# A change to a kernel

A Trainium2 kernel in Tile. Each change is traced through the code before it is run; then its result is given, and at the end why.

## The inputs

From the reference program:

~~~python
kernel_name = 'mk_seq_postln_d4_jaxref_r4_6b13e6'
~~~

The reference program's inputs, by name, type and shape:

~~~text
L0_attn_x: float32 [2, 1024, 1024]
L0_attn_Wqk_w: float32 [256, 1024]
L0_attn_Wqk_b: float32 [256]
L0_attn_Wv_w: float32 [128, 1024]
L0_attn_Wv_b: float32 [128]
L0_attn_Wo_w: float32 [1024, 128]
L0_attn_Wo_b: float32 [1024]
L0_ffn_up: float32 [16, 64, 256]
L0_ffn_down: float32 [16, 256, 64]
L0_ffn_perm: int32 [1024]
L1_attn_conv_w: float32 [3, 1024, 768]
L1_attn_conv_b: float32 [768]
L1_attn_wq: float32 [256, 16, 64]
L1_attn_bq: float32 [16, 64]
L1_attn_wk: float32 [256, 16, 64]
L1_attn_bk: float32 [16, 64]
L1_attn_wv: float32 [256, 16, 64]
L1_attn_bv: float32 [16, 64]
L1_attn_wo: float32 [16, 64, 256]
L1_attn_bo: float32 [256]
L1_attn_proj_w: float32 [256, 1024]
L1_attn_proj_b: float32 [1024]
L1_ffn_weight: float32 [1024, 1024]
L1_ffn_bias: float32 [1024]
L1_ffn_gate_w: float32 [8, 1024]
L1_ffn_in_channel_scale: float32 [8, 1024]
L1_ffn_out_channel_scale: float32 [8, 1024]
L2_attn_in_proj_w: float32 [1024, 4096]
L2_attn_conv_w: float32 [2048, 4]
L2_attn_conv_b: float32 [2048]
L2_attn_x_proj_w: float32 [96, 2048]
L2_attn_dt_proj_w: float32 [2048, 64]
L2_attn_dt_bias: float32 [2048]
L2_attn_A_log: float32 [2048, 16]
L2_attn_D_param: float32 [2048]
L2_attn_out_proj_w: float32 [1024, 2048]
L2_attn_dt_ln_w: float32 [64]
L2_attn_B_ln_w: float32 [16]
L2_attn_C_ln_w: float32 [16]
L2_ffn_w_packed: int32 [1024, 512]
L2_ffn_w_scales: float32 [1024, 8]
L2_ffn_perm: int32 [1024]
L2_ffn_bias: float32 [1024]
L3_attn_Wqkv: float32 [1024, 768]
L3_attn_bqkv: float32 [768]
L3_attn_Wo: float32 [256, 1024]
L3_attn_bo: float32 [1024]
L3_ffn_base_W: float32 [1024, 1024]
L3_ffn_base_b: float32 [1024]
L3_ffn_router_W: float32 [15, 1024]
L3_ffn_router_b: float32 [15]
L3_ffn_A: float32 [8, 16, 1024]
L3_ffn_B: float32 [8, 1024, 16]
L3_ffn_expert_map: int32 [15]
~~~

## The kernel

This version passes the check below. Parts that the changes do not touch are left out, as marked.

~~~python
import math
from contextlib import ExitStack
import concourse.bass as bass
import concourse.tile as tile
from concourse import mybir
from concourse.masks import make_identity
F = mybir.dt.float32
I = mybir.dt.int32
R = mybir.dt.float32r
AF = mybir.ActivationFunctionType
ALU = mybir.AluOpType
AX = mybir.AxisListType
PSUM = bass.MemoryType.PSUM
DRAM = bass.MemoryType.DRAM
P = 128
B = 2
S = 1024
D = 1024
NT = S // P
KD = D // P
HALF = 512
WB = 8
class Net:
    def __init__(self, ctx, tc, ins, out):
        self.tc, self.nc, self.i, self.out = tc, tc.nc, ins, out
        nc = self.nc
        self.const = ctx.enter_context(tc.tile_pool(name="const", bufs=1))
        self.wp = ctx.enter_context(tc.tile_pool(name="wp", bufs=WB))
        self.bp = ctx.enter_context(tc.tile_pool(name="bp", bufs=2))
        self.sp = ctx.enter_context(tc.tile_pool(name="sp", bufs=3))
        self.pp = ctx.enter_context(tc.tile_pool(name="pp", bufs=8, space=PSUM))
        self.dp = ctx.enter_context(tc.tile_pool(name="dp", bufs=1, space=DRAM))
# ... lines 33 to 35 left out
        self.x = c.tile([P, NT, D], F, name="x")
        self.xT = c.tile([P, KD, S + 2], F, name="xT")
        nc.gpsimd.memset(self.xT[:, :, 0:1], 0.0)
        nc.gpsimd.memset(self.xT[:, :, S + 1 : S + 2], 0.0)
        self.ident = c.tile([P, P], F, name="ident")
        make_identity(nc, self.ident)
        self.eps5 = c.tile([P, 1], F, name="eps5")
        nc.gpsimd.memset(self.eps5, 1e-5)
        self.eps6 = c.tile([P, 1], F, name="eps6")
        nc.gpsimd.memset(self.eps6, 1e-6)
        self.one = c.tile([P, 1], F, name="one")
        nc.gpsimd.memset(self.one, 1.0)
        self.sel = c.tile([P, 4, 32], F, name="sel")
        nc.sync.dma_start(self.sel, self.i["l2_sel"])
    def nm(self, s):
        self.count += 1
        return f"{s}_{self.count}"
    def ps(self):
        return self.pp.tile([P, HALF], F, tag="ps", name=self.nm("ps"))
    def small(self, shape, tag, dtype=F):
        return self.sp.tile(shape, dtype, tag=tag, name=self.nm(tag))
    def w(self, src=None, rows=P):
        t = self.wp.tile([P, 1024], F, tag="w", name=self.nm("w"))
        if src is not None:
            n = src.shape[-1]
            self.nc.sync.dma_start(t[:rows, :n], src)
        return t
    def param(self, pool, name, shape, dtype=F):
        t = pool.tile(shape, dtype, name=self.nm(name))
        self.nc.sync.dma_start(t, self.i[name])
        return t
    def row(self, name):
        t = self.bp.tile([P, D], F, tag="row", name=self.nm("row"))
        self.nc.sync.dma_start(t, self.i[name].partition_broadcast(P))
        return t
    def evac(self, out, in_):
        self.evacs += 1
        if self.evacs % 2:
            self.nc.vector.tensor_copy(out, in_)
        else:
            self.nc.scalar.copy(out, in_)
    def mm(self, out, pairs):
        n = len(pairs)
        for j, (lhsT, rhs) in enumerate(pairs):
            self.nc.tensor.matmul(out, lhsT, rhs, start=j == 0, stop=j == n - 1)
    def xcols(self, k, t0, n):
        return self.xT[:, k, 1 + t0 : 1 + t0 + n]
    def load_x(self, b):
        for tt in range(NT):
            self.nc.sync.dma_start(self.x[:, tt, :], self.i["x"][b, tt * P : (tt + 1) * P, :])
            self.to_xT(tt)
    def to_xT(self, tt):
        nc = self.nc
        for g in range(2):
            p = self.ps()
            for j in range(4):
                k = 4 * g + j
                nc.tensor.transpose(p[:, j * P : (j + 1) * P], self.x[:, tt, k * P : (k + 1) * P], self.ident)
            self.evac(
                self.xT[:, 4 * g : 4 * g + 4, 1 + tt * P : 1 + (tt + 1) * P],
                p.rearrange("p (k t) -> p k t", k=4),
            )
    def add_row(self, row):
        for tt in range(NT):
            self.nc.gpsimd.tensor_tensor(self.x[:, tt, :], self.x[:, tt, :], row, ALU.add)
    def add_x(self, tt, half, p):
        xs = self.x[:, tt, half * HALF : (half + 1) * HALF]
        self.nc.vector.tensor_tensor(xs, xs, p, ALU.add)
    def ln(self, tt):
        nc = self.nc
        st = self.small([P, 2, 6], "st")
        for h in range(2):
            nc.vector.bn_stats(st[:, h, :], self.x[:, tt, h * HALF : (h + 1) * HALF])
        mv = self.small([P, 2], "mv")
        nc.vector.bn_aggr(mv, st.rearrange("p a b -> p (a b)"))
        sd = self.small([P, 1], "sd")
        nc.scalar.activation(sd, mv[:, 1:2], AF.Sqrt, bias=self.eps5)
        rs = self.small([P, 1], "rs")
        nc.vector.reciprocal(rs, sd)
        nc.vector.tensor_scalar(self.x[:, tt, :], self.x[:, tt, :], mv[:, 0:1], rs, ALU.subtract, ALU.mult)
    def softmax_rows(self, t, shape, tag):
        nc = self.nc
        p, a, n = shape
        m = self.small([p, a], tag + "m")
        nc.vector.tensor_reduce(m, t, AX.X, ALU.max)
        nc.vector.tensor_tensor(t, t, m.unsqueeze(2).to_broadcast(shape), ALU.subtract)
        nc.scalar.activation(t, t, AF.Exp)
        s = self.small([p, a], tag + "s")
        nc.vector.tensor_reduce(s, t, AX.X, ALU.add)
        r = self.small([p, a], tag + "r")
        nc.vector.reciprocal(r, s)
        nc.vector.tensor_tensor(t, t, r.unsqueeze(2).to_broadcast(shape), ALU.mult)
    def l0_attn(self, b):
# ... lines 129 to 131 left out
        row = self.row("l0_bo")
        self.add_row(row)
        with self.tc.tile_pool(name=self.nm("l0a"), bufs=1) as lp, self.tc.tile_pool(name=self.nm("l0pt"), bufs=2) as ptp:
            bias = self.param(lp, "l0_bqkv", [P, 3])
            qT = lp.tile([P, 2, S], F, name=self.nm("qT"))
            kT = lp.tile([P, 2, S], F, name=self.nm("kT"))
            v = lp.tile([P, NT, 8, 32], F, name=self.nm("v"))
            ao = lp.tile([P, NT, P], F, name=self.nm("ao"))
# ... lines 140 to 143 left out
            nmax = [lp.tile([P, P], F, name=self.nm("nmax")) for _ in range(4)]
            for t in nmax:
                nc.gpsimd.memset(t, 0.0)
            for th in range(2):
                ts = slice(th * HALF, (th + 1) * HALF)
                for s, dst in ((0, qT), (1, kT), (2, v)):
# ... lines 150 to 153 left out
                    st = ptp.tile([P, HALF], F, tag="st", bufs=4, name=self.nm("st"))
# ... lines 155 to 166 left out
            for th in range(2):
# ... lines 168 to 191 left out
                for g in range(2):
                    po = self.ps()
                    for kt in range(NT):
# ... lines 195 to 204 left out
                        pt = ptp.tile([P, 4, HALF], F, tag="pt", bufs=3, name=self.nm("pt"))
# ... lines 206 to 215 left out
                    oT = ptp.tile([P, HALF], F, tag="oT", name=self.nm("oT"))
# ... lines 217 to 223 left out
                    on = ptp.tile([P, 16, 16], F, tag="on", name=self.nm("on"))
# ... lines 225 to 236 left out
                for tt in range(4 * th, 4 * th + 4):
                    p = self.ps()
                    nc.tensor.transpose(p[:, :P], ao[:, tt, :], self.ident)
                    aoT = ptp.tile([P, P], F, tag="aoT", name=self.nm("aoT"))
# ... lines 241 to 247 left out
    def l0_ffn(self, b):
# ... lines 249 to 251 left out
        xd = self.dp.tile([D, S], F, name=self.nm("xd"))
        yd = self.dp.tile([D, S], F, name=self.nm("yd"))
        with self.tc.tile_pool(name=self.nm("l0f"), bufs=1) as lp, self.tc.tile_pool(name=self.nm("l0g"), bufs=2) as gp:
# ... lines 255 to 257 left out
            for j in range(KD):
                t = lp.tile([P, S], F, tag="t", bufs=9, name=self.nm("t"))
# ... lines 260 to 262 left out
                o = gp.tile([P, S], F, tag="o", name=self.nm("o"))
                for th in range(2):
                    po = self.ps()
                    gl = gp.tile([P, 2, 2, HALF], F, tag="g", bufs=3, name=self.nm("g"))
# ... lines 267 to 297 left out
            for k in range(KD):
                t = lp.tile([P, S], F, tag="t", bufs=9, name=self.nm("t"))
# ... lines 300 to 311 left out
    def l1_attn(self, b):
        nc, i = self.nc, self.i
        row = self.row("l1_projb")
        self.add_row(row)
        with self.tc.tile_pool(name=self.nm("l1a"), bufs=1) as lp, self.tc.tile_pool(name=self.nm("l1s"), bufs=2) as spool:
# ... lines 317 to 320 left out
            mask = lp.tile([P, P], F, name=self.nm("mask"))
# ... lines 322 to 326 left out
            qkv = lp.tile([P, 6, S], F, name=self.nm("qkv"))
# ... lines 328 to 342 left out
            for th in range(2):
                ts = slice(th * HALF, (th + 1) * HALF)
                qh = lp.tile([P, 8, HALF], F, tag="qh", name=self.nm("qh"))
                kh = lp.tile([P, 8, HALF], F, tag="kh", name=self.nm("kh"))
                vh = lp.tile([P, 4, D], F, tag="vh", name=self.nm("vh"))
# ... lines 348 to 392 left out
                o2 = spool.tile([P, 2, HALF], F, tag="o2", bufs=1, name=self.nm("o2"))
# ... lines 394 to 417 left out
    def l1_softmax(self, p, mask, spool):
        nc = self.nc
        s = spool.tile([P, 4, P], F, tag="s", bufs=4, name=self.nm("s"))
# ... lines 421 to 423 left out
        nm = self.small([P, 4], "l1m")
        nc.vector.tensor_reduce(nm, s, AX.X, ALU.max, negate=True)
# ... lines 426 to 436 left out
        pt = spool.tile([P, HALF], F, tag="pt", bufs=4, name=self.nm("pt"))
        nc.vector.tensor_copy(pt, p)
        return pt
    def l1_ffn(self, b):
        nc, i = self.nc, self.i
        row = self.row("l1_fb")
        self.add_row(row)
        with self.tc.tile_pool(name=self.nm("l1f"), bufs=1) as lp, self.tc.tile_pool(name=self.nm("l1t"), bufs=2) as tp:
# ... lines 445 to 447 left out
            ws = lp.tile([P, KD, D], R, name=self.nm("ws"))
# ... lines 449 to 454 left out
            rt = lp.tile([P, NT, 8], F, name=self.nm("rt"))
            nc.vector.tensor_copy(rt, p[:, :64].rearrange("p (t e) -> p t e", e=8))
            self.softmax_rows(rt, [P, NT, 8], "l1f")
            rT = lp.tile([8, S], F, name=self.nm("rT"))
# ... lines 459 to 463 left out
            for th in range(2):
                hi = lp.tile([P, KD, HALF], R, tag="hi", name=self.nm("hi"))
                lo = lp.tile([P, KD, HALF], R, tag="lo", name=self.nm("lo"))
# ... lines 467 to 475 left out
                for q in range(4):
                    tt = 4 * th + q
                    for nh in range(2):
# ... lines 479 to 481 left out
                        os = tp.tile([P, HALF], F, tag="os", name=self.nm("os"))
                        nc.scalar.copy(os, p)
                        p = self.ps()
                        self.mm(
                            p, [(t[:, k, q * P : (q + 1) * P], ws[:, k, ns]) for k in range(KD) for t in (hi, lo)]
                        )
                        nc.vector.tensor_tensor(os, os, p, ALU.mult)
                        self.add_x(tt, nh, os)
                    self.ln(tt)
                    self.to_xT(tt)
    def l2_attn(self, b):
        nc, i = self.nc, self.i
        NCH, N, NR = 16, 16, 64
        NF = NR + 2 * N
        with (
            self.tc.tile_pool(name=self.nm("l2a"), bufs=1) as lp,
            self.tc.tile_pool(name=self.nm("l2q"), bufs=3) as qp,
            self.tc.tile_pool(name=self.nm("l2t"), bufs=2) as tp,
        ):
            cw = self.param(lp, "l2_convw", [P, NCH, 4])
            cb = self.param(lp, "l2_convb", [P, NCH])
            dtb = self.param(lp, "l2_dtb", [P, NCH])
            dpar = self.param(lp, "l2_D", [P, NCH])
            A = self.param(lp, "l2_Alog", [P, NCH * N])
            nc.scalar.activation(A, A, AF.Exp)
            nc.vector.tensor_scalar(A, A, -1.0, None, ALU.mult)
            lnw = lp.tile([P, NF], F, name=self.nm("lnw"))
            nc.sync.dma_start(lnw, i["l2_lnw"].partition_broadcast(P))
            wx = lp.tile([P, NCH * NF], F, name=self.nm("wx"))
            for j in range(2):
                nc.sync.dma_start(wx[:, j * 8 * NF : (j + 1) * 8 * NF], i["l2_xp"][j])
            wd = [self.w(i["l2_dtw"][j], NR) for j in range(2)]
            hist = lp.tile([P, NCH, 3], F, name=self.nm("hist"))
            nc.gpsimd.memset(hist, 0.0)
            hst = lp.tile([P, NCH * N], F, name=self.nm("hst"))
            def tmp(tag, bufs=2, n=HALF):
                return tp.tile([P, n], F, tag=tag, bufs=bufs, name=self.nm(tag))
            def dram(tag, n=HALF):
                return [self.dp.tile([P, n], F, name=self.nm(tag)) for _ in range(NCH)]
            xcd, szd, ddd, yd = [[dram(t, n) for _ in range(2)] for t, n in
                                 (("xcd", HALF), ("szd", HALF), ("ddd", 2 * HALF), ("yd", HALF))]
            px = {}
            def l2_in(u, c):
                u0 = u * HALF
                w = self.w(i["l2_in"][c])
                p = self.ps()
                self.mm(p, [(w[:, k * P : (k + 1) * P], self.xcols(k, u0, HALF)) for k in range(KD)])
                xp = tmp("xp", n=HALF + 3)
                nc.gpsimd.tensor_copy(xp[:, 0:3], hist[:, c, :])
                nc.scalar.copy(xp[:, 3:], p)
                nc.gpsimd.tensor_copy(hist[:, c, :], xp[:, HALF:])
                w = self.w(i["l2_in"][16 + c])
                p = self.ps()
                self.mm(p, [(w[:, k * P : (k + 1) * P], self.xcols(k, u0, HALF)) for k in range(KD)])
                acc = tmp("xo")
                nc.scalar.activation(acc, xp[:, 0:HALF], AF.Identity, scale=cw[:, c, 0:1], bias=cb[:, c : c + 1])
                for k in range(1, 4):
                    nc.vector.scalar_tensor_tensor(
                        acc, xp[:, k : k + HALF], cw[:, c, k : k + 1], acc, ALU.mult, ALU.add
                    )
                nc.scalar.activation(acc, acc, AF.Silu)
                nc.sync.dma_start(xcd[u][c][:], acc)
                sz = tmp("zo")
                nc.scalar.activation(sz, p, AF.Silu)
                nc.sync.dma_start(szd[u][c][:], sz)
                if c == 0:
                    px[u] = self.ps()
                nc.tensor.matmul(
                    px[u][:NF, :], wx[:, c * NF : (c + 1) * NF], acc, start=c == 0, stop=c == NCH - 1
                )
            def l2_norm(u):
                raw = tmp("xo")
                nc.scalar.copy(raw[:NF, :], px[u][:NF, :])
                p = self.ps()
                for tt in range(4):
                    nc.tensor.transpose(
                        p[:, tt * NF : (tt + 1) * NF], raw[:NF, tt * P : (tt + 1) * P], self.ident[:NF, :NF]
                    )
                pT = self.ps()
                pn = tmp("pn", 1, 4 * NF)
                nc.scalar.activation(pn, p[:, : 4 * NF], AF.Square)
                ss = self.small([P, 4, 3], "ss")
                parts = ((0, NR), (NR, N), (NR + N, N))
                pnv, pv = [t.rearrange("p (t f) -> p t f", f=NF) for t in (pn, p[:, : 4 * NF])]
                for j, (lo, n) in enumerate(parts):
                    nc.vector.tensor_reduce(ss[:, :, j], pnv[:, :, lo : lo + n], AX.X, ALU.add)
                nc.scalar.activation(ss[:, :, 0:1], ss[:, :, 0:1], AF.Sqrt, bias=self.eps6, scale=1.0 / NR)
                nc.scalar.activation(ss[:, :, 1:3], ss[:, :, 1:3], AF.Sqrt, bias=self.eps6, scale=1.0 / N)
                rr = self.small([P, 4, 3], "rr")
                nc.vector.reciprocal(rr, ss)
                for tt in range(4):
                    for j, (lo, n) in enumerate(parts):
                        nc.vector.scalar_tensor_tensor(
                            pnv[:, tt, lo : lo + n], pv[:, tt, lo : lo + n], rr[:, tt, j : j + 1],
                            lnw[:, lo : lo + n], ALU.mult, ALU.mult,
                        )
                    nc.tensor.transpose(pT[:NF, tt * P : (tt + 1) * P], pnv[:, tt, :], self.ident)
                dbc = tp.tile([NF, HALF], F, tag="dbc", bufs=1, name=self.nm("dbc"))
                nc.vector.tensor_copy(dbc, pT[:NF, :])
                bcd = self.dp.tile([2 * N, HALF], F, name=self.nm("bcd"))
                nc.sync.dma_start(bcd[:], dbc[NR:NF, :])
                br, cr = tmp("br", 1), tmp("cr", 1)
                for t, r0 in ((br, 0), (cr, N)):
                    nc.sync.dma_start(t, bcd[r0 : r0 + N, :].unsqueeze(1).to_broadcast([N, 8, HALF]))
                return dbc, br, cr
            def l2_dt(u, c, dbc):
                p = self.ps()
                nc.tensor.matmul(
                    p, wd[c // 8][:NR, (c % 8) * P : (c % 8 + 1) * P], dbc[0:NR, :], start=True, stop=True
                )
                xc = tmp("xi")
                nc.sync.dma_start(xc, xcd[u][c][:])
                e, one, lg = tmp("e", 1), tmp("one", 1), tmp("lg", 1)
                dd = tmp("dd", n=2 * HALF)
                dt, dtx = dd[:, 0:HALF], dd[:, HALF:]
                nc.scalar.activation(e, p, AF.Abs, bias=dtb[:, c : c + 1])
                nc.scalar.activation(e, e, AF.Exp, scale=-1.0)
                nc.vector.tensor_scalar(dt, p, dtb[:, c : c + 1], 0.0, ALU.add, ALU.max)
                nc.scalar.activation(one, e, AF.Identity, bias=self.one)
                nc.scalar.activation(lg, one, AF.Ln)
                nc.vector.scalar_tensor_tensor(e, one, 1.0, e, ALU.subtract, ALU.subtract)
                nc.gpsimd.tensor_tensor(lg, lg, e, ALU.subtract)
                nc.gpsimd.tensor_tensor(dt, dt, lg, ALU.add)
                nc.gpsimd.tensor_tensor(dtx, dt, xc, ALU.mult)
                nc.sync.dma_start(ddd[u][c][:], dd)
            def l2_scan(u, c, br, cr):
                xc, sz = tmp("xs"), tmp("zs")
                nc.sync.dma_start(xc, xcd[u][c][:])
                nc.sync.dma_start(sz, szd[u][c][:])
                py = self.ps()
                rows = ddd[u][c].rearrange("(j q d) t -> q d j t", j=4, q=4)
                for q in range(4):
                    dt = qp.tile([P, 4, HALF], F, tag="dt", bufs=2, name=self.nm("dt"))
                    h = qp.tile([P, 4, HALF], F, tag="h", name=self.nm("h"))
                    for t, t0 in ((dt, 0), (h, HALF)):
                        for j in range(4):
                            nc.sync.dma_start(
                                t[:, j], rows[q][:, j, t0 : t0 + HALF].unsqueeze(0).to_broadcast([N, 8, HALF])
                            )
                    nc.gpsimd.tensor_tensor(h, h, br.unsqueeze(1).to_broadcast([P, 4, HALF]), ALU.mult)
                    g0 = c * 16 + 4 * q
                    for j in range(4):
                        dA = self.ps()
                        nc.scalar.activation(dA, dt[:, j, :], AF.Exp, scale=A[:, g0 + j : g0 + j + 1])
                        nc.vector.tensor_tensor_scan(
                            h[:, j, :], dA, h[:, j, :], hst[:, g0 + j : g0 + j + 1] if u else 0.0, ALU.mult, ALU.add
                        )
                    if u == 0:
                        nc.scalar.copy(hst[:, g0 : g0 + 4], h[:, :, HALF - 1])
                    nc.vector.tensor_tensor(h, h, cr.unsqueeze(1).to_broadcast([P, 4, HALF]), ALU.mult)
                    for j in range(4):
                        r = slice(32 * j, 32 * j + 32)
                        nc.tensor.matmul(py[r, :], self.sel[:, q, :], h[:, j, :], start=q == 0, stop=q == 3)
                nc.vector.scalar_tensor_tensor(xc, xc, dpar[:, c : c + 1], py, ALU.mult, ALU.add)
                nc.vector.tensor_tensor(xc, xc, sz, ALU.mult)
                nc.sync.dma_start(yd[u][c][:], xc)
            def l2_out(u):
                for nh in range(2):
                    acc = [self.ps() for _ in range(4)]
                    for c2 in range(NCH // 2):
                        w = self.w(i["l2_out"][nh, c2])
                        y = self.w()
                        for cc in range(2):
                            nc.sync.dma_start(y[:, cc * HALF : (cc + 1) * HALF], yd[u][2 * c2 + cc][:])
                        for cc in range(2):
                            c = 2 * c2 + cc
                            for tt in range(4):
                                nc.tensor.matmul(
                                    acc[tt],
                                    y[:, cc * HALF + tt * P : cc * HALF + (tt + 1) * P],
                                    w[:, cc * HALF : (cc + 1) * HALF],
                                    start=c == 0,
                                    stop=c == NCH - 1,
                                )
                    for tt in range(4):
                        self.add_x(4 * u + tt, nh, acc[tt])
                for tt in range(4):
                    self.ln(4 * u + tt)
                    self.to_xT(4 * u + tt)
            for c in range(NCH):
                l2_in(0, c)
            nbc = l2_norm(0)
            for u in range(2):
                dbc, br, cr = nbc
                l2_dt(u, 0, dbc)
                for c in range(NCH):
                    if c < NCH - 1:
                        l2_dt(u, c + 1, dbc)
                    l2_scan(u, c, br, cr)
                    if u == 0:
                        l2_in(1, c)
                if u == 0:
                    nbc = l2_norm(1)
                l2_out(u)
    def l2_dequant(self):
        nc, i = self.nc, self.i
        self.wq = self.dp.tile([D, D], F, name="wq")
        with self.tc.tile_pool(name="deq", bufs=1) as lp:
            idx = self.param(lp, "l2_perm", [P, 4, 2], I)
            for c in range(4):
                sc = self.w()
                for g in range(2):
                    nc.sync.dma_start(
                        sc[64 * g : 64 * g + 64, :], i["l2_scales"][2 * c + g].partition_broadcast(64)
                    )
                pk = lp.tile([P, D], I, tag="pk", name=self.nm("pk"))
                nc.sync.dma_start(pk, i["l2_packed"][c * P : (c + 1) * P, :])
                for s in range(2):
                    q = lp.tile([P, D], I, tag="q", name=self.nm("q"))
                    if s == 0:
                        nc.vector.tensor_scalar(q, pk, 15, None, ALU.bitwise_and)
                    else:
                        nc.vector.tensor_scalar(q, pk, 4, 15, ALU.logical_shift_right, ALU.bitwise_and)
                    f = self.w()
                    nc.vector.scalar_tensor_tensor(f, q, 8.0, sc, ALU.subtract, ALU.mult)
                    nc.gpsimd.indirect_dma_start(
                        out=self.wq[:],
                        out_offset=bass.IndirectOffsetOnAxis(ap=idx[:, c, s : s + 1], axis=0),
                        in_=f,
                        in_offset=None,
                    )
    def l2_ffn(self, b):
        row = self.row("l2_fb")
        self.add_row(row)
        wt = [self.w(self.wq[k * P : (k + 1) * P, :]) for k in range(KD)]
        for tt in range(NT):
            for nh in range(2):
                p = self.ps()
                self.mm(p, [(self.xcols(k, tt * P, P), wt[k][:, nh * HALF : (nh + 1) * HALF]) for k in range(KD)])
                self.add_x(tt, nh, p)
            self.ln(tt)
            self.to_xT(tt)
    def l3_attn(self, b):
        nc, i = self.nc, self.i
        row = self.row("l3_bo")
        self.add_row(row)
        wt = [self.w(i["l3_wqkv"][k]) for k in range(KD)]
        with self.tc.tile_pool(name=self.nm("l3a"), bufs=1) as lp, self.tc.tile_pool(name=self.nm("l3p"), bufs=2) as tp:
            bqk = self.param(lp, "l3_bqk", [P, 4])
            bv = lp.tile([P, 256], F, name=self.nm("bv"))
            nc.sync.dma_start(bv, i["l3_bv"].partition_broadcast(P))
            qk = lp.tile([P, 4, S], F, name=self.nm("qk"))
            v = lp.tile([P, NT, 256], F, name=self.nm("v"))
# ... lines 725 to 738 left out
            for th in range(2):
                pt = lp.tile([P, NT, HALF], F, tag="pt", bufs=2, name=self.nm("pt"))
                rinv = lp.tile([P, 4], F, tag="rinv", bufs=2, name=self.nm("rinv"))
                for q in range(4):
# ... lines 743 to 756 left out
                    pr = tp.tile([P, S], F, tag="pr", name=self.nm("pr"))
# ... lines 758 to 772 left out
                oT = tp.tile([P, 2, HALF], F, tag="oT", bufs=1, name=self.nm("oT"))
# ... lines 774 to 789 left out
    def l3_ffn(self, b):
        nc, i = self.nc, self.i
        NR = 15
        row = self.row("l3_fb")
        self.add_row(row)
        with self.tc.tile_pool(name=self.nm("l3f"), bufs=1) as lp:
            rw = self.param(lp, "l3_rw", [P, KD, NR])
            rb = lp.tile([P, NR], F, name=self.nm("rb"))
            nc.sync.dma_start(rb, i["l3_rb"].partition_broadcast(P))
            mp = self.param(lp, "l3_map", [NR, 1], I)
            mf = lp.tile([NR, 1], F, name=self.nm("mf"))
            nc.vector.tensor_copy(mf, mp)
            ei = lp.tile([NR, 8, 16], I, name=self.nm("ei"))
            nc.gpsimd.iota(ei, pattern=[[1, 8], [0, 16]], base=0, channel_multiplier=0)
            oh = lp.tile([NR, P], F, name=self.nm("oh"))
            nc.vector.tensor_copy(oh, ei.rearrange("p a b -> p (a b)"))
            nc.vector.tensor_scalar(oh, oh, mf, None, ALU.is_equal)
            before = lp.tile([P, NR, NR], F, name=self.nm("before"))
# ... lines 808 to 815 left out
            pr = lp.tile([P, NT, NR], F, name=self.nm("pr"))
# ... lines 817 to 826 left out
            gt = lp.tile(sh, F, name=self.nm("gt"))
            eq = lp.tile(sh, F, name=self.nm("eq"))
# ... lines 829 to 833 left out
            rank = lp.tile([P, NT, NR], F, name=self.nm("rank"))
            nc.vector.tensor_reduce(rank, gt, AX.X, ALU.add)
            nc.vector.scalar_tensor_tensor(pr, rank, 7.5, pr, ALU.is_lt, ALU.mult)
            prT = lp.tile([NR, S], F, name=self.nm("prT"))
# ... lines 838 to 843 left out
            hT = lp.tile([P, S], F, name=self.nm("hT"))
# ... lines 845 to 854 left out
            for tt in range(NT):
# ... lines 856 to 865 left out
                nc.sync.dma_start(self.out[b, tt * P : (tt + 1) * P, :], self.x[:, tt, :])
def net_kernel(tc, ins, out):
    with ExitStack() as ctx:
        net = Net(ctx, tc, ins, out)
# ... lines 870 to 879 left out
def layouts(g):
    import numpy as np
    c = np.ascontiguousarray
    def rows(w, per):
        k, n = w.shape
        return c(w.reshape(k // (per * P), per, P, n).transpose(0, 2, 1, 3).reshape(-1, P, per * n))
    def cols(v):
        return c(v.reshape(-1, P).T)
    o = {"x": c(g("L0_attn_x"))}
    w = g("L0_attn_Wqk_w").reshape(P, 2, D)
    bias = g("L0_attn_Wqk_b").reshape(P, 2)
# ... lines 891 to 898 left out
    cw = g("L1_attn_conv_w").reshape(3, KD, P, 6, P)
# ... lines 900 to 911 left out
    o["l1_fb"] = c(g("L1_ffn_bias"))
    o["l1_gate"] = rows(g("L1_ffn_gate_w").T, 8)[0].reshape(P, KD, 8)
    o["l1_ics"] = c(g("L1_ffn_in_channel_scale"))
    o["l1_ocs"] = c(g("L1_ffn_out_channel_scale"))
    w = g("L2_attn_in_proj_w").reshape(KD, P, 32, P)
    o["l2_in"] = c(w.transpose(2, 1, 0, 3).reshape(32, P, 1024))
    o["l2_convw"] = c(g("L2_attn_conv_w").reshape(16, P, 4).transpose(1, 0, 2))
    o["l2_convb"] = cols(g("L2_attn_conv_b"))
    o["l2_xp"] = rows(g("L2_attn_x_proj_w").T, 8)
    o["l2_dtw"] = c(g("L2_attn_dt_proj_w").T.reshape(64, 2, 1024).transpose(1, 0, 2))
    o["l2_dtb"] = cols(g("L2_attn_dt_bias"))
    o["l2_Alog"] = c(g("L2_attn_A_log").reshape(16, 4, 4, 8, 16).transpose(4, 3, 0, 2, 1).reshape(P, 256))
    eye = np.eye(32, dtype=np.float32).reshape(4, 8, 32)
    o["l2_sel"] = c(np.tile(eye.transpose(1, 0, 2), (16, 1, 1)))
    o["l2_D"] = cols(g("L2_attn_D_param"))
    w = g("L2_attn_out_proj_w").T.reshape(8, 2, P, 2, HALF)
    o["l2_out"] = c(w.transpose(3, 0, 2, 1, 4).reshape(2, 8, P, 1024))
    o["l2_lnw"] = np.concatenate([g("L2_attn_dt_ln_w"), g("L2_attn_B_ln_w"), g("L2_attn_C_ln_w")])
    o["l2_packed"] = c(g("L2_ffn_w_packed").T)
    o["l2_scales"] = c(g("L2_ffn_w_scales").T)
    o["l2_perm"] = c(g("L2_ffn_perm").reshape(4, P, 2).transpose(1, 0, 2))
    o["l2_fb"] = c(g("L2_ffn_bias"))
    o["l3_wqkv"] = rows(g("L3_attn_Wqkv"), 1)
    o["l3_bqk"] = cols(g("L3_attn_bqkv")[:512])
    o["l3_bv"] = c(g("L3_attn_bqkv")[512:])
    o["l3_wo"] = rows(g("L3_attn_Wo"), 1)
    o["l3_bo"] = c(g("L3_attn_bo"))
    o["l3_fw"] = rows(g("L3_ffn_base_W").T, 1)
# ... lines 940 to 946 left out
def kernel(**inputs):
# ... lines 948 to 952 left out
    ins = {
        name: nc.dram_tensor(name, a.shape, mybir.dt.from_np(a.dtype), kind="ExternalInput").ap()
        for name, a in arrays.items()
    }
    out = nc.dram_tensor("out", (B, S, D), F, kind="ExternalOutput").ap()
# ... lines 958 to 962 left out
~~~

## The check

Each version is built for the chip and then run in the instruction-level simulator with its race detector on. The run must end, and the outputs must be finite and agree with the reference within bounds. A version can fail by a data race, a semaphore race, a deadlock, NaN or inf, wrong values, a read of memory that it has not written, or a refusal by the build. The simulator fills memory that was never written with NaN and refuses most reads of bytes that still belong to an earlier tile. Tile gives a tile its slot at its first write; tiles of one tag take their slots in the order in which the code first writes them, while other ready work may be reordered; a deadlock over slots is found when the kernel is built.

## Change 1, to the kernel above

~~~diff
--- before.py
+++ after.py
@@ -493,6 +493,7 @@
         nc, i = self.nc, self.i
         NCH, N, NR = 16, 16, 64
         NF = NR + 2 * N
+        SL = 8 * NCH
         with (
             self.tc.tile_pool(name=self.nm("l2a"), bufs=1) as lp,
             self.tc.tile_pool(name=self.nm("l2q"), bufs=3) as qp,
@@ -511,44 +512,57 @@
             for j in range(2):
                 nc.sync.dma_start(wx[:, j * 8 * NF : (j + 1) * 8 * NF], i["l2_xp"][j])
             wd = [self.w(i["l2_dtw"][j], NR) for j in range(2)]
+            w = self.w(i["l2_rep"])
+            rep = lp.tile([P, 8, P], R, name=self.nm("rep"))
+            nc.scalar.copy(rep.rearrange("p g n -> p (g n)"), w)
             hist = lp.tile([P, NCH, 3], F, name=self.nm("hist"))
             nc.gpsimd.memset(hist, 0.0)
             hst = lp.tile([P, NCH * N], F, name=self.nm("hst"))
             def tmp(tag, bufs=2, n=HALF):
                 return tp.tile([P, n], F, tag=tag, bufs=bufs, name=self.nm(tag))
-            def dram(tag, n=HALF):
-                return [self.dp.tile([P, n], F, name=self.nm(tag)) for _ in range(NCH)]
-            xcd, szd, ddd, yd = [[dram(t, n) for _ in range(2)] for t, n in
-                                 (("xcd", HALF), ("szd", HALF), ("ddd", 2 * HALF), ("yd", HALF))]
-            px = {}
-            def l2_in(u, c):
-                u0 = u * HALF
-                w = self.w(i["l2_in"][c])
-                p = self.ps()
-                self.mm(p, [(w[:, k * P : (k + 1) * P], self.xcols(k, u0, HALF)) for k in range(KD)])
+            def dram(tag, shape, dtype=F):
+                return [[self.dp.tile(shape, dtype, name=self.nm(tag)) for _ in range(NCH)] for _ in range(2)]
+            xcd, szd, yd = [dram(t, [P, HALF]) for t in ("xcd", "szd", "yd")]
+            dxd = dram("dxd", [32, 4, HALF])
+            hld = dram("hld", [P, 2, HALF])
+            px, norms, hl, hs, dA, py = {}, {}, {}, {}, {}, {}
+            late = {}
+            def at(k, f, *args):
+                late.setdefault(k, []).append((f, args))
+            def l2_x(u, c, p):
                 xp = tmp("xp", n=HALF + 3)
-                nc.gpsimd.tensor_copy(xp[:, 0:3], hist[:, c, :])
+                nc.scalar.copy(xp[:, 0:3], hist[:, c, :])
                 nc.scalar.copy(xp[:, 3:], p)
-                nc.gpsimd.tensor_copy(hist[:, c, :], xp[:, HALF:])
-                w = self.w(i["l2_in"][16 + c])
-                p = self.ps()
-                self.mm(p, [(w[:, k * P : (k + 1) * P], self.xcols(k, u0, HALF)) for k in range(KD)])
+                nc.scalar.copy(hist[:, c, :], xp[:, HALF:])
+                nc.scalar.activation(p, xp[:, 0:HALF], AF.Identity, scale=cw[:, c, 0:1], bias=cb[:, c : c + 1])
+                return xp
+            def l2_taps(c, p, xp):
+                for k in range(1, 4):
+                    nc.vector.scalar_tensor_tensor(p, xp[:, k : k + HALF], cw[:, c, k : k + 1], p, ALU.mult, ALU.add)
+            def l2_silu(u, c, p, zo):
                 acc = tmp("xo")
-                nc.scalar.activation(acc, xp[:, 0:HALF], AF.Identity, scale=cw[:, c, 0:1], bias=cb[:, c : c + 1])
-                for k in range(1, 4):
-                    nc.vector.scalar_tensor_tensor(
-                        acc, xp[:, k : k + HALF], cw[:, c, k : k + 1], acc, ALU.mult, ALU.add
-                    )
-                nc.scalar.activation(acc, acc, AF.Silu)
+                nc.scalar.activation(acc, p, AF.Silu)
+                nc.scalar.activation(zo, zo, AF.Silu)
                 nc.sync.dma_start(xcd[u][c][:], acc)
-                sz = tmp("zo")
-                nc.scalar.activation(sz, p, AF.Silu)
-                nc.sync.dma_start(szd[u][c][:], sz)
+                nc.sync.dma_start(szd[u][c][:], zo)
+                return acc
+            def l2_px(u, c, acc):
                 if c == 0:
                     px[u] = self.ps()
                 nc.tensor.matmul(
                     px[u][:NF, :], wx[:, c * NF : (c + 1) * NF], acc, start=c == 0, stop=c == NCH - 1
                 )
+            def l2_in(u, c):
+                u0 = u * HALF
+                pz, p = self.ps(), self.ps()
+                for t, m in ((pz, 16), (p, 0)):
+                    w = self.w(i["l2_in"][m + c])
+                    self.mm(t, [(w[:, k * P : (k + 1) * P], self.xcols(k, u0, HALF)) for k in range(KD)])
+                xp = l2_x(u, c, p)
+                zo = tmp("zo")
+                nc.scalar.copy(zo, pz)
+                l2_taps(c, p, xp)
+                l2_px(u, c, l2_silu(u, c, p, zo))
             def l2_norm(u):
                 raw = tmp("xo")
                 nc.scalar.copy(raw[:NF, :], px[u][:NF, :])
@@ -557,7 +571,6 @@
                     nc.tensor.transpose(
                         p[:, tt * NF : (tt + 1) * NF], raw[:NF, tt * P : (tt + 1) * P], self.ident[:NF, :NF]
                     )
-                pT = self.ps()
                 pn = tmp("pn", 1, 4 * NF)
                 nc.scalar.activation(pn, p[:, : 4 * NF], AF.Square)
                 ss = self.small([P, 4, 3], "ss")
@@ -567,6 +580,7 @@
                     nc.vector.tensor_reduce(ss[:, :, j], pnv[:, :, lo : lo + n], AX.X, ALU.add)
                 nc.scalar.activation(ss[:, :, 0:1], ss[:, :, 0:1], AF.Sqrt, bias=self.eps6, scale=1.0 / NR)
                 nc.scalar.activation(ss[:, :, 1:3], ss[:, :, 1:3], AF.Sqrt, bias=self.eps6, scale=1.0 / N)
+                nc.scalar.preload_act_table_set("natural_log_exp_and_others")
                 rr = self.small([P, 4, 3], "rr")
                 nc.vector.reciprocal(rr, ss)
                 for tt in range(4):
@@ -575,67 +589,252 @@
                             pnv[:, tt, lo : lo + n], pv[:, tt, lo : lo + n], rr[:, tt, j : j + 1],
                             lnw[:, lo : lo + n], ALU.mult, ALU.mult,
                         )
+                pT = self.ps()
+                for tt in range(4):
                     nc.tensor.transpose(pT[:NF, tt * P : (tt + 1) * P], pnv[:, tt, :], self.ident)
-                dbc = tp.tile([NF, HALF], F, tag="dbc", bufs=1, name=self.nm("dbc"))
-                nc.vector.tensor_copy(dbc, pT[:NF, :])
+                dbc = tp.tile([NF, HALF], F, tag="dbc", bufs=2, name=self.nm("dbc"))
+                nc.scalar.copy(dbc, pT[:NF, :])
                 bcd = self.dp.tile([2 * N, HALF], F, name=self.nm("bcd"))
                 nc.sync.dma_start(bcd[:], dbc[NR:NF, :])
-                br, cr = tmp("br", 1), tmp("cr", 1)
+                br, cr = tmp("br"), tmp("cr", 1)
                 for t, r0 in ((br, 0), (cr, N)):
                     nc.sync.dma_start(t, bcd[r0 : r0 + N, :].unsqueeze(1).to_broadcast([N, 8, HALF]))
-                return dbc, br, cr
-            def l2_dt(u, c, dbc):
+                norms[u] = [dbc, br, cr, None]
+            def l2_cr(u):
+                norms[u][3] = self.ps()
+                nc.scalar.copy(norms[u][3], norms[u][2])
+            def l2_dt(u, c, k):
                 p = self.ps()
                 nc.tensor.matmul(
-                    p, wd[c // 8][:NR, (c % 8) * P : (c % 8 + 1) * P], dbc[0:NR, :], start=True, stop=True
+                    p, wd[c // 8][:NR, (c % 8) * P : (c % 8 + 1) * P], norms[u][0][0:NR, :], start=True, stop=True
                 )
-                xc = tmp("xi")
+                xc = tmp("xi", 1)
                 nc.sync.dma_start(xc, xcd[u][c][:])
                 e, one, lg = tmp("e", 1), tmp("one", 1), tmp("lg", 1)
-                dd = tmp("dd", n=2 * HALF)
-                dt, dtx = dd[:, 0:HALF], dd[:, HALF:]
-                nc.scalar.activation(e, p, AF.Abs, bias=dtb[:, c : c + 1])
-                nc.scalar.activation(e, e, AF.Exp, scale=-1.0)
-                nc.vector.tensor_scalar(dt, p, dtb[:, c : c + 1], 0.0, ALU.add, ALU.max)
-                nc.scalar.activation(one, e, AF.Identity, bias=self.one)
-                nc.scalar.activation(lg, one, AF.Ln)
-                nc.vector.scalar_tensor_tensor(e, one, 1.0, e, ALU.subtract, ALU.subtract)
-                nc.gpsimd.tensor_tensor(lg, lg, e, ALU.subtract)
-                nc.gpsimd.tensor_tensor(dt, dt, lg, ALU.add)
-                nc.gpsimd.tensor_tensor(dtx, dt, xc, ALU.mult)
-                nc.sync.dma_start(ddd[u][c][:], dd)
-            def l2_scan(u, c, br, cr):
-                xc, sz = tmp("xs"), tmp("zs")
+                dt, dtx = lg, xc
+                hi = tp.tile([P, HALF], R, tag="hi", bufs=1, name=self.nm("hi"))
+                lo = tp.tile([P, HALF], R, tag="lo", bufs=1, name=self.nm("lo"))
+                def act1():
+                    nc.scalar.activation(e, p, AF.Abs, bias=dtb[:, c : c + 1])
+                    nc.scalar.activation(e, e, AF.Exp, scale=-1.0)
+                def act2():
+                    nc.vector.tensor_scalar(p, p, dtb[:, c : c + 1], 0.0, ALU.add, ALU.max)
+                    nc.scalar.activation(one, e, AF.Identity, bias=self.one)
+                    nc.scalar.activation(lg, one, AF.Ln)
+                def pool1():
+                    nc.gpsimd.tensor_scalar(one, one, 1.0, None, ALU.subtract)
+                    nc.gpsimd.tensor_tensor(e, e, one, ALU.subtract)
+                    nc.gpsimd.tensor_tensor(lg, lg, e, ALU.add)
+                def sum1():
+                    nc.vector.tensor_tensor(dt, lg, p, ALU.add)
+                def parts():
+                    nc.scalar.copy(hi, dt)
+                    nc.gpsimd.tensor_tensor(dtx, dt, xc, ALU.mult)
+                    for j in range(4):
+                        nc.sync.dma_start(dxd[u][c][:, j, :], dtx[32 * j : 32 * j + 32, :])
+                def low():
+                    nc.gpsimd.tensor_tensor(lo, dt, hi.bitcast(F), ALU.subtract)
+                    for s, t in ((0, hi), (1, lo)):
+                        nc.sync.dma_start(hld[u][c][:, s, :], t.bitcast(F))
+                def load():
+                    t = qp.tile([P, 2, HALF], F, tag="hl", bufs=2, name=self.nm("hl"))
+                    for s in range(2):
+                        nc.sync.dma_start(
+                            t[64 * s : 64 * s + 64], hld[u][c][:, s, :].rearrange("(a r) t -> r a t", a=2)
+                        )
+                    hl[u, c] = t
+                for n, f in enumerate((act1, act2, pool1, sum1, parts, low)):
+                    at(k + 1 + n, f)
+                at(k + 8, load)
+            def of(k):
+                return k // SL, k % SL // 8, k % 8 // 2, k % 2
+            def rows(k):
+                u, c, q, jj = of(k)
+                h = qp.tile([P, 2, HALF], F, tag="h", bufs=9, name=self.nm("h"))
+                src = dxd[u][c][8 * q : 8 * q + 8, 2 * jj : 2 * jj + 2, :].rearrange("d j t -> d (j t)")
+                nc.sync.dma_start(
+                    h.rearrange("p j t -> p (j t)"), src.unsqueeze(0).to_broadcast([N, 8, 2 * HALF])
+                )
+                hs[k] = h
+            def times_b(k):
+                nc.gpsimd.tensor_tensor(
+                    hs[k], hs[k], norms[of(k)[0]][1].unsqueeze(1).to_broadcast([P, 2, HALF]), ALU.mult
+                )
+            def decay(k, m):
+                u, c, q, jj = of(k)
+                dA[k, m] = self.ps()
+                nc.tensor.matmul(dA[k, m], rep[:, 4 * m + q, :], hl[u, c][:, jj, :].bitcast(R), start=True, stop=True)
+                g = 16 * c + 4 * q + 2 * jj + m
+                nc.scalar.activation(dA[k, m], dA[k, m], AF.Exp, scale=A[:, g : g + 1])
+            def scan(k, m):
+                u, c, q, jj = of(k)
+                g = 16 * c + 4 * q + 2 * jj + m
+                nc.vector.tensor_tensor_scan(
+                    hs[k][:, m, :], dA.pop((k, m)), hs[k][:, m, :], hst[:, g : g + 1] if u else 0.0, ALU.mult, ALU.add
+                )
+            def keep(k):
+                u, c, q, jj = of(k)
+                if u == 0:
+                    g = 16 * c + 4 * q + 2 * jj
+                    nc.scalar.copy(hst[:, g : g + 2], hs[k][:, :, HALF - 1])
+            def times_c(k):
+                nc.vector.tensor_tensor(
+                    hs[k], hs[k], norms[of(k)[0]][3].unsqueeze(1).to_broadcast([P, 2, HALF]), ALU.mult
+                )
+            def states(k):
+                u, c, q, _ = of(k)
+                if q == 0:
+                    py[u, c] = self.ps()
+                for j in range(4):
+                    nc.tensor.matmul(
+                        py[u, c][32 * j : 32 * j + 32, :], self.sel[:, q, :], hs[k - 1 + j // 2][:, j % 2, :],
+                        start=q == 0, stop=q == 3,
+                    )
+            def y_in(k):
+                u, c = k // SL, k % SL // 8
+                xc, sz = tmp("xs", 1), tmp("zs", 1)
                 nc.sync.dma_start(xc, xcd[u][c][:])
                 nc.sync.dma_start(sz, szd[u][c][:])
-                py = self.ps()
-                rows = ddd[u][c].rearrange("(j q d) t -> q d j t", j=4, q=4)
-                for q in range(4):
-                    dt = qp.tile([P, 4, HALF], F, tag="dt", bufs=2, name=self.nm("dt"))
-                    h = qp.tile([P, 4, HALF], F, tag="h", name=self.nm("h"))
-                    for t, t0 in ((dt, 0), (h, HALF)):
-                        for j in range(4):
-                            nc.sync.dma_start(
-                                t[:, j], rows[q][:, j, t0 : t0 + HALF].unsqueeze(0).to_broadcast([N, 8, HALF])
-                            )
-                    nc.gpsimd.tensor_tensor(h, h, br.unsqueeze(1).to_broadcast([P, 4, HALF]), ALU.mult)
-                    g0 = c * 16 + 4 * q
-                    for j in range(4):
-                        dA = self.ps()
-                        nc.scalar.activation(dA, dt[:, j, :], AF.Exp, scale=A[:, g0 + j : g0 + j + 1])
-                        nc.vector.tensor_tensor_scan(
-                            h[:, j, :], dA, h[:, j, :], hst[:, g0 + j : g0 + j + 1] if u else 0.0, ALU.mult, ALU.add
+                return xc, sz
+            def y_out(k, xc, sz):
+                u, c = k // SL, k % SL // 8
+                p = py.pop((u, c))
+                nc.vector.scalar_tensor_tensor(p, xc, dpar[:, c : c + 1], p, ALU.mult, ALU.add)
+                nc.vector.tensor_tensor(sz, sz, p, ALU.mult)
+                nc.sync.dma_start(yd[u][c][:], sz)
+            def ins(u, k0):
+                def one(u, c):
+                    u0 = u * HALF
+                    w = {}
+                    def load():
+                        for m in (16, 0):
+                            w[m] = self.w(i["l2_in"][m + c])
+                    def call(m, k, now):
+                        if k == 0:
+                            w[m, 0] = self.ps()
+                        p = w[m, 0]
+                        nc.tensor.matmul(
+                            p, w[m][:, k * P : (k + 1) * P], self.xcols(k, u0, HALF), start=k == 0, stop=k == KD - 1
                         )
-                    if u == 0:
-                        nc.scalar.copy(hst[:, g0 : g0 + 4], h[:, :, HALF - 1])
-                    nc.vector.tensor_tensor(h, h, cr.unsqueeze(1).to_broadcast([P, 4, HALF]), ALU.mult)
-                    for j in range(4):
-                        r = slice(32 * j, 32 * j + 32)
-                        nc.tensor.matmul(py[r, :], self.sel[:, q, :], h[:, j, :], start=q == 0, stop=q == 3)
-                nc.vector.scalar_tensor_tensor(xc, xc, dpar[:, c : c + 1], py, ALU.mult, ALU.add)
-                nc.vector.tensor_tensor(xc, xc, sz, ALU.mult)
-                nc.sync.dma_start(yd[u][c][:], xc)
-            def l2_out(u):
+                        if k == KD - 1 and m:
+                            def z():
+                                w["z"] = tmp("zo")
+                                nc.scalar.copy(w["z"], p)
+                            at(now + 1, z)
+                        elif k == KD - 1:
+                            def x():
+                                w["x"] = l2_x(u, c, p)
+                            at(now + 1, x)
+                            at(now + 2, lambda: l2_taps(c, p, w["x"]))
+                            def s():
+                                w["s"] = l2_silu(u, c, p, w["z"])
+                                nc.scalar.preload_act_table_set("natural_log_exp_and_others")
+                            at(now + 3, s)
+                            at(now + 5, lambda: l2_px(u, c, w["s"]))
+                            if c == NCH - 1:
+                                at(now + 6, l2_norm, u)
+                                for c1 in range(2):
+                                    at(now + 8 + 8 * c1, l2_dt, u, c1, now + 8 + 8 * c1)
+                    return load, [(call, m, k) for m in (16, 0) for k in range(KD)]
+                return [one(u, c) for c in range(NCH)]
+            def outs(u):
+                w = {}
+                def load(nh, pr, c2):
+                    wt = self.w(i["l2_out"][nh, c2])
+                    y = self.w()[:, :HALF].rearrange("p (c t) -> p c t", c=2)
+                    for cc in range(2):
+                        nc.sync.dma_start(y[:, cc, :], yd[u][2 * c2 + cc][:, pr * 2 * P : (pr + 1) * 2 * P])
+                    w["w", nh, pr, c2] = wt, y
+                def call(nh, pr, c2, cc, t, now):
+                    if c2 == 0 and cc == 0:
+                        w[nh, pr, t] = self.ps()
+                    p = w[nh, pr, t]
+                    wt, y = w["w", nh, pr, c2]
+                    last = c2 == NCH // 2 - 1 and cc == 1
+                    nc.tensor.matmul(
+                        p, y[:, cc, t * P : (t + 1) * P], wt[:, cc * HALF : (cc + 1) * HALF],
+                        start=c2 == 0 and cc == 0, stop=last,
+                    )
+                    if last:
+                        at(now + 1, self.add_x, 4 * u + 2 * pr + t, nh, p)
+                return [
+                    (lambda v=(nh, pr, c2): load(*v), [(call, nh, pr, c2, cc, t) for cc in range(2) for t in range(2)])
+                    for pr in range(2) for nh in range(2) for c2 in range(NCH // 2)
+                ]
+            for c in range(NCH):
+                l2_in(0, c)
+            BEFORE = 16
+            with self.tc.manual_schedule():
+                fill = []
+                for n, (load, calls) in enumerate(ins(1, 0)):
+                    fill.append((load, calls))
+                todo, ahead = [], []
+                def take(units, lead):
+                    for n, (load, calls) in enumerate(units):
+                        ahead.append((len(todo) - lead, load))
+                        todo.extend(calls)
+                take(fill, 20)
+                taken = 0
+                l2_norm(0)
+                l2_dt(0, 0, -BEFORE)
+                for k in range(-BEFORE, 2 * SL + 6):
+                    if k == -BEFORE + 8:
+                        l2_dt(0, 1, k)
+                    if k == SL + 12:
+                        take(outs(0), 8)
+                    if k == -1 or k == SL:
+                        l2_cr(max(k, 0) // SL)
+                    n = (5 * (k + BEFORE + 1)) // 2 - (5 * (k + BEFORE)) // 2 if k < SL else 1 + (k % 6 == 0)
+                    batch = []
+                    for _ in range(n):
+                        while ahead and ahead[0][0] <= taken:
+                            ahead.pop(0)[1]()
+                        if taken < len(todo):
+                            batch.append(todo[taken])
+                            taken += 1
+                    def pe(last=False):
+                        while batch and (last or len(batch) > n - 1):
+                            f, *args = batch.pop(0)
+                            f(*args, k)
+                    live = 0 <= k < 2 * SL
+                    if 0 <= k + 6 < 2 * SL:
+                        rows(k + 6)
+                    if 0 <= k + 2 < 2 * SL:
+                        times_b(k + 2)
+                    pe()
+                    if 0 <= k + 1 < 2 * SL:
+                        decay(k + 1, 0)
+                    if live:
+                        scan(k, 0)
+                    if k % 2 == 1 and 0 <= k - 2 < 2 * SL:
+                        states(k - 2)
+                    if 0 <= k - 1 < 2 * SL:
+                        keep(k - 1)
+                    for f, args in late.pop(k, []):
+                        f(*args)
+                    pe(True)
+                    if 0 <= k + 1 < 2 * SL:
+                        decay(k + 1, 1)
+                    if live:
+                        scan(k, 1)
+                    if 0 <= k - 1 < 2 * SL:
+                        times_c(k - 1)
+                    if live and k % 8 == 4:
+                        v = y_in(k)
+                        at(k + 5, lambda k=k, v=v: y_out(k, *v))
+                    if live and k % 8 == 0:
+                        c = k % SL // 8
+                        if c < NCH - 2:
+                            l2_dt(k // SL, c + 2, k)
+                while late:
+                    for f, args in late.pop(min(late)):
+                        f(*args)
+            def tail(u, first):
+                if first:
+                    for tt in range(4):
+                        self.ln(4 * u + tt)
+                        self.to_xT(4 * u + tt)
+                    return
                 for nh in range(2):
                     acc = [self.ps() for _ in range(4)]
                     for c2 in range(NCH // 2):
@@ -658,21 +857,8 @@
                 for tt in range(4):
                     self.ln(4 * u + tt)
                     self.to_xT(4 * u + tt)
-            for c in range(NCH):
-                l2_in(0, c)
-            nbc = l2_norm(0)
-            for u in range(2):
-                dbc, br, cr = nbc
-                l2_dt(u, 0, dbc)
-                for c in range(NCH):
-                    if c < NCH - 1:
-                        l2_dt(u, c + 1, dbc)
-                    l2_scan(u, c, br, cr)
-                    if u == 0:
-                        l2_in(1, c)
-                if u == 0:
-                    nbc = l2_norm(1)
-                l2_out(u)
+            tail(0, True)
+            tail(1, False)
     def l2_dequant(self):
         nc, i = self.nc, self.i
         self.wq = self.dp.tile([D, D], F, name="wq")
@@ -922,6 +1108,7 @@
     o["l2_dtb"] = cols(g("L2_attn_dt_bias"))
     o["l2_Alog"] = c(g("L2_attn_A_log").reshape(16, 4, 4, 8, 16).transpose(4, 3, 0, 2, 1).reshape(P, 256))
     eye = np.eye(32, dtype=np.float32).reshape(4, 8, 32)
+    o["l2_rep"] = c(np.tile(np.eye(64, dtype=np.float32).reshape(64, 8, 1, 8).repeat(16, 2).reshape(64, 1024), (2, 1)))
     o["l2_sel"] = c(np.tile(eye.transpose(1, 0, 2), (16, 1, 1)))
     o["l2_D"] = cols(g("L2_attn_D_param"))
     w = g("L2_attn_out_proj_w").T.reshape(8, 2, P, 2, HALF)
~~~

### Trace

1. Hunks in order.
 - `SL = 8 * NCH` = 128 steps per half.
 - New `rep` [P,8,P] float32r, copied on ScalarE from a `w` tile. The `ddd` DRAM tiles become `dxd` and `hld`.
 - `l2_in` splits into `l2_x`, `l2_taps`, `l2_silu`, `l2_px`; the convolution now runs in PSUM tiles `pz`, `p`.
 - `l2_norm`: `pT` is first written later, `dbc` and `br` get two slots, the result goes to `norms[u]`. `l2_cr` puts `cr` in a PSUM tile.
 - `l2_dt` is cut into stages queued with `at`. Tags `xi`, `e`, `one`, `lg`, `hi`, `lo` have one slot each.
 - New `rows`, `times_b`, `decay`, `scan`, `keep`, `times_c`, `states`, `y_in`, `y_out`; `h` has 9 slots of 4 KiB, `hl` 2.
 - `ins`, `outs`, then the loop under `self.tc.manual_schedule()`, k from -16 to 261; then `tail`. `layouts` gains `l2_rep`.

2. Space per partition, printed tiles.
 - `const`: 32768 + 32832 + 512 + 512 plus a few small ones.
 - `wp` 32768, `bp` 8192. About 107,600 so far.
 - `lp`: 256+64+64+64+1024+384+6144+4096+192+1024 = 13,312.
 - `qp`: 9×4096 + 2×4096 = 45,056.
 - `tp`: xp 4120, xo 4096, zo 4096, pn 1536, dbc 4096, br 4096, cr 2048, six single tags 12288, xs and zs 4096 = 40,472.
 - The sum is about 206,440 of about 212,992 (208 KiB). The `sp` tags are a few bytes each; lines 33 to 35 are left out. No overflow shows in the printed lines.

3. New operands. `decay` multiplies `rep[:, 4 * m + q, :]` by `hl[u, c][:, jj, :].bitcast(R)`, both 128 partitions, into 512 fp32 columns, one bank. `hl` holds the high half on partitions 0-63 and the low half on 64-127; `l2_rep` is the 64-row eye tiled twice, so the product adds hi + lo. GpSimd touches only `one`, `e`, `lg`, `dt`, `lo`, `hs`, all SBUF; `norms[u][1]` is `br`, SBUF. VectorE has one PSUM tensor in `scan`, `times_c`, `sum1` and `y_out`. `l2_taps` names `p` as addend and output with `xp` in SBUF, also one PSUM input. These are legal.

4. Does `states` read the right tiles? At odd k it is called with k-2, which is odd, so `hs[k - 1 + j // 2]` covers both pairs of q. `times_c(k-2)` ran at the end of step k-1. Order and index agree.

5. PE feed. `n` alternates 2, 3 with t = k + 16, and floor(5t/2) calls precede step t. First trip, k = -16: calls 0 and 1. A middle one, k = 25 (t = 41): calls 102 to 104. `ins` has 16×16 = 256 calls, and call 255 falls at t = 102, k = 86. That is c = 15, m = 0, k = KD-1, so `at(now + 6, l2_norm, u)` queues `l2_norm(1)` at 92.

6. PSUM slots, 8 in tag `ps`. At k = 25, before `decay(26, 0)`: `cr`, `px[1]`, `py` of c = 2 (held until `y_out` at 25), the `p` of `l2_dt` from 24, dA(25,0), dA(25,1), and two `ins` tiles (x of c = 5 finishes at 41 in t, z of c = 6 has begun). That is 8, and the decay needs a ninth. Does that close a cycle? The next release is `scan(25, 0)` on VectorE; of the PSUM tiles it needs only dA(25,0), already written. TensorE waits, VectorE goes on, the slot comes back. No cycle among engine queues here.

7. `l2_dt` spacing. Its stages run at k+1 (act1), k+2 (act2), k+3 (pool1), k+4 (sum1), k+5 (parts), k+6 (low), and `load` at k+8. In half 0 normal calls are at k%8 == 0, 8 apart: -16, -8, 0, 8, ..., 104. With that spacing each one-slot tile is released by k+6, before the next call. The single slots hold for these.

8. The other callers: `at(now + 8 + 8 * c1, l2_dt, u, c1, now + 8 + 8 * c1)` with now = 86 gives `l2_dt(1, 0, 94)` at step 94 and `l2_dt(1, 1, 102)` at 102. Does a normal call fall inside 94 to 100? At k = 96, c = 96//8 = 12 < 14, so `l2_dt(0, 14, 96)` runs. It is two steps after the first, and the six-step chain is still open.

9. Follow the `xi` slot. `l2_dt(1,0)` writes `xc` by `nc.sync.dma_start(xc, xcd[u][c][:])` at 94. Its last readers are the stores `nc.sync.dma_start(dxd[u][c][:, j, :], dtx[...])` in `parts`, at step 99. The call at 96 takes a new `xi` tile, `tmp("xi", 1)`, and first-writes it by another `nc.sync` load. With one slot that load waits for the step-99 stores. Both are on the sync queue, and the load is written first. The Trainium skill ("DMA: Bandwidth & Descriptors") states that a DMA's semaphore wait sits on the issuing sequencer before dispatch, so the stores behind it are never issued. A cycle.

10. Does the same happen without DMA? Step 98 runs `sum1` of (1,0), then `act2` of (0,14), whose `nc.scalar.activation(lg, one, AF.Ln)` first-writes the next `lg`. The older `lg` is `dt`, read at 99 by `nc.scalar.copy(hi, dt)` and at 100 by `low`. ScalarE waits at the `Ln` for a copy that is later in its own strict FIFO queue (the Trainium skill, "PSUM — Partial Sum Buffer", states that FIFO). A second cycle, independent of the first.

11. Could reordering escape it? The block is inside `manual_schedule()`, whose placement in the code pins issue order. First writes of `xi` keep code order in any case, and saving it would at least need the step-99 stores and copy ahead of the step-96 load and step-98 `Ln`. That freedom is the residual doubt. The pair 102 and 104 (`l2_dt(1,1)`, `l2_dt(0,15)`) repeats the same overlap.

12. Remaining places. `l2_norm(1)` at 92 adds one PSUM tile to `cr`, `px`, `py`, dt `p` and two dA: 7, with `px` freed after `raw`; fits. `cr` has one slot, but `l2_cr(0)` at -1 has read it long before. `l2_cr(1)` at 128 overlaps the old copy for one step, with no `ins` tiles live; fits. `hist` is used only from ScalarE after the memset, ordered by Tile.

13. Weighing. Values, operands and space show no fault. The slot cycles on `xi` and `lg` at steps 94 to 99 hold for every schedule that keeps the written order per engine, and a slot deadlock is found at build time, before any run. The forecast is a deadlock from the two overlapping `l2_dt` chains.

Verdict before the run: it deadlocks (chance of passing: 12 in 100).

### Result

The version deadlocked.

~~~text
DeadlockException: Deadlock detected!
Tile row_3196_13277 (needed by I-13278, InstDMACopy from kernel.py::69) is waiting for a slot of tag 'row' of pool 'bp' (bufs=2); all of that tag's slots are held by row_2952_12185, row_3025_12547.
Tile lg_2129_8547 (needed by I-8586, InstActivation from kernel.py::623) is waiting for a slot of tag 'lg' of pool 'l2t_1250' (bufs=1); all of that tag's slots are held by lg_2114_8492.
Tile xi_2126_8543 (needed by I-8544, InstDMACopy from kernel.py::612) is waiting for a slot of tag 'xi' of pool 'l2t_1250' (bufs=1); all of that tag's slots are held by xi_2111_8488.
Tile ps_2148_8643 (needed by I-8644, InstMatmult from kernel.py::666) is waiting for a slot of tag 'ps' of pool 'pp' (bufs=8); all of that tag's slots are held by ps_1586_6031, ps_2125_8541, ps_2137_8587, ps_2139_8595, ps_2140_8599, ps_2141_8614, ps_2143_8622, ps_2144_8631.
If the tiles on a line above must be live at the same time, raise bufs= for their tag or give some of them another tag.
  line 1145, in kernel: with tile.TileContext(nc) as tc:
~~~

## Trying a fix

Steps 8 to 10 found it: `xi_2111` and `lg_2114` belong to `l2_dt(1, 0, 94)`, `xi_2126` and `lg_2129` to `l2_dt(0, 14, 96)`. The `ps` and `row` lines follow from that stall. The early calls need places in the eight-step grid.

~~~diff
--- before.py
+++ after.py
@@ -734,6 +734,4 @@
                             if c == NCH - 1:
                                 at(now + 6, l2_norm, u)
-                                for c1 in range(2):
-                                    at(now + 8 + 8 * c1, l2_dt, u, c1, now + 8 + 8 * c1)
                     return load, [(call, m, k) for m in (16, 0) for k in range(KD)]
                 return [one(u, c) for c in range(NCH)]
@@ -827,4 +825,6 @@
                         if c < NCH - 2:
                             l2_dt(k // SL, c + 2, k)
+                        elif k < SL:
+                            l2_dt(1, c + 2 - NCH, k)
                 while late:
                     for f, args in late.pop(min(late)):
~~~

Calls now fall at 104, 112, 120 and 128, so each chain ends before the next begins. For (1, 0), `parts` at 117 precedes `rows(128)` at 122, and `load` at 120 precedes its first `decay` at 127. The third `hl` waits only for reads ending at 118, so two slots suffice. No space is added. Steps after 98, with `outs` and `tail`, and the numerical result are still unseen; that is the remaining risk. Chance of passing: 84 in 100.

The patched version passed the check.

The pass confirms that the overlapping chains were the fault and that the `ps` and `row` waits were its consequences; it does not test the earlier starts apart, and the patched version was not run on a chip. The patch cures the fault. It gives up only the early start: half 1's first two `l2_dt` calls move from 94 and 102 to 112 and 120. The second pair, 102 and 104, is mended with the first.

## Why change 1 failed

The rule, which follows from the message and the code: a wait for a slot must not hold back that slot's own release, whether the release stands behind it on one queue or depends on it through other queues. The two cycles that steps 9 and 10 name are of the first kind. In the kernel before the change each `l2_dt` wrote its whole chain before the next call began, so every reader of the old `e`, `one` and `lg` stood ahead of the next first write in their single slots.

On a chip. The build stops while the instructions are being ordered, so no program exists and nothing reaches a chip.

The trace in hindsight. Steps 8 to 10 decided it, and they hold. Step 1 is wrong to put the convolution in both `pz` and `p`: it runs in `p` alone, and `pz` holds the other projection, which is copied to `zo`. Step 3's list of what GpSimd touches is incomplete: `parts` and `low` also use `xc` and `hi`, and `hist` is cleared there. All are in SBUF, so its conclusion stands. Recounting gives the same k = 86, the same space sums, and 7 PSUM tiles at step 92.

Step 11 rested on a guess about what `manual_schedule()` pins; the result settles that the order was not rescued. Step 6 holds: the tiles at k = 25 close no cycle, and the `ps` wait in the message is that of `decay(102, 0)`, written after the `Ln` at which ScalarE has stopped. The second pair, 102 and 104, is not shown by the message; the patched version has neither pair, and its pass shows that the remaining steps hide no further slot cycle.

To carry over. When a software pipeline issues a multi-step chain from two places, list the issue steps of both and compare the smallest distance with the chain's length wherever its tags have one slot. Then see whether the new tile's first write stands ahead of the old tile's last reader on the same queue, or ahead of anything that this reader waits for.
